# A change to a kernel

A Trainium2 kernel in raw Bass. Each change is traced through the code before it is run; then its result is given, and at the end why.

## The inputs

The reference program's inputs, by name, type and shape:

~~~text
L0_attn_x: float32 [4, 1024, 256]
L0_attn_wq: float32 [256, 256]
L0_attn_bq: float32 [256]
L0_attn_wk: float32 [256, 256]
L0_attn_bk: float32 [256]
L0_attn_wv: float32 [256, 256]
L0_attn_bv: float32 [256]
L0_attn_wo: float32 [256, 256]
L0_attn_bo: float32 [256]
L0_ffn_wqkv: float32 [2, 256, 1536]
L0_ffn_q_scale: float32 [2, 64]
L0_ffn_k_scale: float32 [2, 64]
L0_ffn_wo: float32 [2, 512, 256]
L0_ffn_ln_g: float32 [2, 256]
L0_ffn_ln_b: float32 [2, 256]
L0_ffn_w1: float32 [2, 256, 1364]
L0_ffn_b1: float32 [2, 1364]
L0_ffn_w2: float32 [2, 682, 256]
L0_ffn_b2: float32 [2, 256]
~~~

## The kernel

This version passes the check below. Parts that the changes do not touch are left out, as marked.

~~~python
# ... lines 1 to 4 stand in the diff
F32 = mybir.dt.float32
F32R = mybir.dt.float32r
BF16 = mybir.dt.bfloat16
ALU = mybir.AluOpType
ACT = mybir.ActivationFunctionType
AX = mybir.AxisListType
P = 128
B, T, D = 4, 1024, 256
KD = D // P
NT = T // P
CH = 512
NC = T // CH
TC = CH // P
H1, HD1 = 16, 16
HG = 4
NG = H1 // HG
GF = HG * HD1
VW = 32
# ... lines 23 to 25 left out
INNER = H2 * HD2
HID = int(D * 4 * 2 / 3)
QK_SCALE = 8.0
HT = -(-HID // P)
# ... lines 30 to 33 left out
WCOLS = DOWN0 + HT * D
# ... lines 35 to 38 left out
def as_float(ap):
    return ap.bitcast(F32)
class Count:
    def __init__(self, sem, per, credit=0):
        self.sem, self.per, self.credit = sem, per, credit
    def of(self, iteration, item):
        return iteration * self.per + (item + 1 + self.credit)
# ... lines 46 to 48 left out
def prepare(nc, x_all, ident, neg_half, passed, a):
    with ExitStack() as ctx:
        sb = lambda name, shape, dt=F32: ctx.enter_context(nc.sbuf_tensor(name, shape, dt))
        ps = lambda name, shape: ctx.enter_context(nc.psum_tensor(name, shape, F32))
        sem = lambda name: ctx.enter_context(nc.semaphore(name))
# ... lines 54 to 64 left out
        xn_t = sb("xn_t", [P, KD, T])
# ... lines 66 to 73 left out
        x_in = sem("x_in")
# ... lines 75 to 84 left out
        v_ready = Count(sem("v_ready"), NT, 8)
# ... lines 86 to 97 left out
        def _(sp):
            def load_x(b):
                if b >= 1:
                    sp.wait_ge(x_in, 16 * b)
                sp.dma_start(x_all[:, b * NT:(b + 1) * NT, :],
                             a["x"][b].rearrange("(t p) d -> p t d", p=P)).then_inc(x_in, 16)
# ... lines 104 to 140 left out
        def _(dve):
# ... lines 142 to 148 left out
            def statistics(b, tiles):
                dve.wait_ge(x_in, b * 16 + 16)
# ... lines 151 to 163 left out
            def normalise(b, t):
                dve.wait_ge(turned_ready.sem, turned_ready.of(b, t - 2))
                dve.tensor_scalar(xn[:, t % 2, :], x_all[:, bass.ds(b * NT + t, 1), :], mean[:, t:t + 1],
                                  rstd[:, t:t + 1], ALU.subtract, ALU.mult).then_inc(xn_ready.sem, 1)
            def copy_v(b, t):
                dve.wait_ge(v_ready.sem, v_ready.of(b, t))
# ... lines 170 to 176 left out
            def mid_low(b, i):
# ... lines 178 to 180 left out
                dve.tensor_tensor(parts[:, i % 4, 2, :], rest[:, i % 4, :], parts[:, i % 4, 1, :],
                                  ALU.subtract).then_inc(low_ready.sem, 1)
            def batch(b, more):
                for t in range(TC):
                    copy_v(b, t)
                for i in range(NI):
                    if i == TC:
# ... lines 188 to 190 left out
                        if more:
                            take_over(b + 1)
                    if i < TC:
                        normalise(b, TC + i)
                        if more:
# ... lines 196 to 198 left out
                    elif more:
# ... lines 200 to 215 left out
        def _(pool):
# ... lines 217 to 223 left out
            def batch(b, more):
                for i in range(NI):
                    if more and i == TC:
# ... lines 227 to 229 left out
                    pool.tensor_tensor(rest[:, i % 4, :], full[:, i % 4, :], parts[:, i % 4, 0, :],
                                       ALU.subtract).then_inc(rest_ready.sem, 1)
# ... lines 232 to 236 left out
        def _(act):
# ... lines 238 to 240 left out
            def copy_turned(b, t):
                act.wait_ge(turned_ready.sem, turned_ready.of(b, t))
                act.wait_ge(qk_ready.sem, qk_ready.of(b, (t // TC + 1) * 2 * KD - 1 - NI))
                act.copy(xn_t[:, :, t * P:(t + 1) * P],
# ... lines 245 to 251 left out
            def batch(b, more):
                for i in range(NI):
# ... lines 254 to 256 left out
                    elif more:
# ... lines 258 to 264 left out
        def _(pe):
            pe.sem_inc(turned_ready.sem, turned_ready.credit)
            pe.sem_inc(v_ready.sem, v_ready.credit)
# ... lines 268 to 274 left out
            def project_v(b, t):
# ... lines 276 to 280 left out
                mm.then_inc(v_ready.sem, 1)
# ... lines 282 to 288 left out
            def batch(b, more):
                for i in range(NI):
# ... lines 291 to 296 left out
                    elif more:
# ... lines 298 to 305 left out
NS = len(SETS)
DIAGONAL = [n for n, (c, kt) in enumerate(SETS) if kt >= c * TC]
def first_query(c, kt):
    return max(0, kt - c * TC) * P
PIECES = [(qt, k0, min(CH, (qt + 1) * P - k0)) for qt in range(NT) for k0 in range(0, (qt + 1) * P, CH)]
NP = len(PIECES)
SHIFT = 2
SLOTS = 4
# ... lines 314 to 316 left out
def beside():
    columns = [CH - first_query(*SETS[n]) for n in range(NS) for h in range(HG)]
    pieces, shift, taken, upto, i = [], {}, 0, 0, 0
    for at, cols in enumerate(columns):
        upto += cols * 1.08
        first = i
# ... lines 323 to 329 left out
        pieces.append(i - first)
    return pieces, shift
PIECES_AT, SHIFT_AT = beside()
def causal_attention(nc, x_all, ident, ident_b, causal_b, passed, a):
    with ExitStack() as ctx:
        sb = lambda name, shape, dt=F32: ctx.enter_context(nc.sbuf_tensor(name, shape, dt))
        ps = lambda name: ctx.enter_context(nc.psum_tensor(name, [P, CH], F32))
        sem = lambda name: ctx.enter_context(nc.semaphore(name))
        q_stack = sb("q_stack", [P, SLOTS, HG, T], BF16)
        k_stack = sb("k_stack", [P, SLOTS, HG, T], BF16)
        v_sb = sb("v_sb", [P, SLOTS, NT, HG * VW])
# ... lines 341 to 349 left out
        w_high = sb("w_high", [P, WCOLS])
# ... lines 351 to 353 left out
        PIECE = WCOLS // 4
# ... lines 355 to 357 left out
        s_ps = [ps(f"s_ps{i}") for i in range(3)]
        o_ps, ot_ps = ps("o_ps"), ps("ot_ps")
        shift_ps = ot_ps
        def count(name, items, credit=0):
            return Count(sem(name), SLOTS * items, credit)
# ... lines 363 to 365 left out
        pv_done = count("pv_done", NS, 3)
# ... lines 367 to 382 left out
        def groups(eng, group, first):
            first((0, 0))
# ... lines 385 to 398 left out
        def _(sp):
            for c in range(NC):
                sp.sem_inc(att_stored[c], 16)
            def load(g):
                slot = g % SLOTS
                if g >= SLOTS:
                    sp.wait_ge(pv_done.sem, when(pv_done, (g // SLOTS - 1, slot), NS, NS - 1))
                for r, (qp, kp) in enumerate(TERMS):
                    for stack, which, part in ((q_stack, 0, qp), (k_stack, 1, kp)):
                        sp.dma_start(stack[r * HD1:(r + 1) * HD1, slot, :, :],
                                     a["qk_scratch"][which, g, part].rearrange("(h d) t -> d h t", d=HD1))\
                            .then_inc(stack_in[slot], 16)
                sp.dma_start(v_sb[:, slot], a["v_scratch"][g]).then_inc(stack_in[slot], 16)
# ... lines 412 to 415 left out
            def spread_shift(g, half):
                sp.wait_ge(shift_copied.sem, when(shift_copied, (g // SLOTS, g % SLOTS), 2, half))
                for part in range(SHIFT):
                    sp.dma_start(q_stack[STK + part:STK + part + 1, g % SLOTS, half * HALF:(half + 1) * HALF, :],
                                 shift_sb[part * HALF * NT:(part + 1) * HALF * NT, half, :]).then_inc(shift_in[half], 16)
            def load_ffn_weights(l):
# ... lines 422 to 425 left out
                dmas = [(up[:, :, 0:whole], w1[:, :, 0:whole]),
# ... lines 427 to 431 left out
                for dst, src in dmas:
                    sp.dma_start(dst, src).then_inc(w_in, 16)
            def store_ffn_weights(l):
                sp.wait_ge(w_low_done.sem, w_low_done.of(l, 3))
                for part, tile in enumerate((w_high, w_raw)):
                    sp.dma_start(a["ffn_weights"][l, part], tile[:, :]).then_inc(w_stored, 16)
# ... lines 438 to 465 left out
        def _(pe):
            for c in (pv_done, shift_ready):
# ... lines 468 to 470 left out
            def score_piece(group, i):
                slot, h, (qt, k0, kw) = group[1], i // NP, PIECES[i % NP]
                pe.wait_ge(piece_done.sem, when(piece_done, group, NP * HG, i - 3))
                last = k0 + kw == (qt + 1) * P
                mm = pe.matmul(s_ps[i % 3][:, 0:kw], q_stack[0:STK, slot, h, qt * P:(qt + 1) * P],
                               k_stack[0:STK, slot, h, k0:k0 + kw], start=True, stop=not last)
                if last:
                    mm = pe.matmul(s_ps[i % 3][:, kw - P:kw], ident_b[:, :], causal_b[:, :], start=False, stop=True)
# ... lines 479 to 493 left out
            def add_values(group, n):
# ... lines 495 to 502 left out
                for h in range(HG):
                    mm = pe.matmul(o_ps[h * VW:(h + 1) * VW, q0:CH], v_sb[:, slot, kt, h * VW:(h + 1) * VW],
                                   probs[:, n % 3, h, q0:CH], start=kt == 0, stop=kt == (c + 1) * TC - 1,
                                   tile_position=(0, h * VW))
                mm.then_inc(pv_done.sem, 1)
# ... lines 508 to 512 left out
            def first(group):
# ... lines 514 to 552 left out
            groups(pe, group_work, first)
        @block.scalar
        def _(act):
            for c in (exp_done, o_copied):
                act.sem_inc(c.sem, c.credit)
            def copy_shift(group, half):
                act.wait_ge(shift_ready.sem, when(shift_ready, group, 2, half))
                act.copy(shift_sb[:, half, :], shift_ps[0:SR, 0:P]).then_inc(shift_copied.sem, 1)
            def exponential(group, i):
                n, h = i // HG, i % HG
                q0 = first_query(*SETS[n])
                if h == 0:
                    act.wait_ge(pv_done.sem, when(pv_done, group, NS, n - 3))
                act.wait_ge(st_ready.sem, when(st_ready, group, NS * HG, i))
                act.activation(probs[:, n % 3, h, q0:CH], st_ps[i % 3][:, q0:CH], ACT.Exp).then_inc(exp_done.sem, 1)
            def copy_output(group, c):
                act.wait_ge(pv_done.sem, when(pv_done, group, NS, (NS if c else TC) - 1))
                act.copy(o_sb[:, c, :], o_ps[:, :]).then_inc(o_copied.sem, 1)
            def high_parts(l):
# ... lines 572 to 574 left out
                for i in range(4):
                    cols = slice(i * PIECE, (i + 1) * PIECE)
                    act.copy(as_fast(w_high[:, cols]), w_raw[:, cols]).then_inc(w_high_done.sem, 1)
            def first(group):
# ... lines 579 to 594 left out
            groups(act, group_work, first)
        @block.vector
        def _(dve):
            for c in (piece_done, att_ready):
                dve.sem_inc(c.sem, c.credit)
            def reduce_piece(group, i):
                h, (qt, k0, kw) = i // NP, PIECES[i % NP]
                dve.wait_ge(s_ready.sem, when(s_ready, group, NP * HG, i))
                dve.tensor_reduce(piece_negmax[:, h, i % NP:i % NP + 1], s_ps[i % 3][:, 0:kw], AX.X, ALU.max,
# ... lines 604 to 606 left out
            def join(group, half):
                h = slice(half * HALF, (half + 1) * HALF)
# ... lines 609 to 616 left out
                dve.tensor_tensor(negmax_parts[:, half, 1], negmax[:, h, :], negmax_parts[:, half, 0],
                                  ALU.subtract).then_inc(parts_done.sem, 1)
# ... lines 619 to 627 left out
            def first(group):
# ... lines 629 to 643 left out
            groups(dve, group_work, first)
        @block.gpsimd
        def _(pool):
# ... lines 647 to 654 left out
            def low_parts(l):
                for i in range(4):
                    cols = slice(i * PIECE, (i + 1) * PIECE)
                    pool.wait_ge(w_high_done.sem, w_high_done.of(l, i))
                    pool.tensor_tensor(as_fast(w_raw[:, cols]), w_raw[:, cols], w_high[:, cols], ALU.subtract)\
# ... lines 660 to 674 left out
def project_causal(nc, x_all, ident, neg_half, passed, a):
    with ExitStack() as ctx:
        sb = lambda name, shape, dt=F32: ctx.enter_context(nc.sbuf_tensor(name, shape, dt))
        ps = lambda name: ctx.enter_context(nc.psum_tensor(name, [P, CH], F32))
        sem = lambda name: ctx.enter_context(nc.semaphore(name))
        count = lambda name, credit=0, per=NT: Count(sem(name), per, credit)
# ... lines 681 to 780 left out
        def _(act):
            for c in (att_t_ready, xt_copied):
                act.sem_inc(c.sem, c.credit)
            def copy_att(b, t):
                act.wait_ge(at_ready.sem, at_ready.of(b, t))
                act.wait_ge(y_ready.sem, y_ready.of(b, t - 2))
                act.copy(att_t[:, t % 2], at_ps[t % 2][:, 0:D].rearrange("p (k t) -> p k t", k=KD))\
                   .then_inc(att_t_ready.sem, 1)
            def copy_xt(b, t):
# ... lines 790 to 792 left out
                act.copy(xn_t[:, c, :, (t % TC) * P:(t % TC + 1) * P],
# ... lines 794 to 814 left out
        def _(dve):
# ... lines 816 to 829 left out
            def normalise(b, t):
                dve.wait_ge(rstd_ready.sem, rstd_ready.of(b, t))
                dve.wait_ge(xt_ready.sem, xt_ready.of(b, t - 2))
                dve.tensor_scalar(xn[:, t % 2, :], x1[:, t % 4, :], mean_var[:, t % 4, 0:1], rstd[:, t % 4:t % 4 + 1],
                                  ALU.subtract, ALU.mult).then_inc(xn_ready.sem, 1)
# ... lines 835 to 839 left out
PAIRS = H2 // 2
PW = 2 * WIN
WPC = CH // WIN
UNITS = NT * PAIRS
GROUPS = UNITS // 2
# ... lines 845 to 850 stand in the diff
LAST = DEPTH * B - 1
def place(u, h):
    q = u % PAIRS
    return q // 2 * 2 + h, q % 2
def layers(nc, ident, neg_half, passed, a):
    with ExitStack() as ctx:
        sb = lambda name, shape, dt=F32: ctx.enter_context(nc.sbuf_tensor(name, shape, dt))
        sem = lambda name: ctx.enter_context(nc.semaphore(name))
        count = lambda name, per, credit=0: Count(sem(name), per, credit)
        qkv_ps = ctx.enter_context(nc.psum_tensor("qkv_ps", [P, 3 * CH], F32))
        turn_ps, s0, s1, pt_ps, o_ps = [ctx.enter_context(nc.psum_tensor(n, [P, CH], F32))
                                        for n in ("turn_ps2", "s2_ps0", "s2_ps1", "pt_ps2", "o_ps2")]
        q_ps, v_ps, s_ps = qkv_ps[:, 0:2 * CH], qkv_ps[:, 2 * CH:3 * CH], (s0, s1)
# ... lines 864 to 870 stand in the diff
        w_down = lambda part, j, m: w_ffn[:, part, DOWN0 + j * D + m * P:DOWN0 + j * D + (m + 1) * P]
        b_up = sb("b_up", [P, 2, HT])
# ... lines 873 to 877 left out
        band = sb("band", [P, PW])
        x_in = sb("x_in", [P, KD, T + 1])
        x_mid = sb("x_mid", [P, KD, T + 1])
        squares = sb("squares", [P, 2 * INNER])
        inv_norm = sb("inv_norm", [P, 2 * H2])
        sum_sq = sb("sum_sq", [P, 2, 2 * H2])
        qn = sb("qn", [P, 2 * INNER])
# ... lines 885 to 898 stand in the diff
        rstd = sb("rstd2", [P, NT])
        hn = sb("hn", [P, TC, D])
# ... lines 901 to 907 left out
        parts_in = sem("parts_in")
        qkv_go = count("qkv_go", 1)
# ... lines 910 to 915 stand in the diff
        q_ready = count("q_ready", NT)
        v_ready = count("v_ready2", NT, 1)
# ... lines 918 to 936 left out
        pv_done = count("pv_done2", GROUPS, 2)
        o_copied = count("o_copied2", NT, 1)
        wo_ready = count("wo_ready", NC * KD, 4)
# ... lines 940 to 960 left out
        fin_stored = sem("fin_stored")
        block = ctx.enter_context(nc.Block())
# ... lines 963 to 969 stand in the diff
                             (head_scale[:, j + 1, 0:half], a[name][l, half:HD2].partition_broadcast(P)),
                             (head_scale[:, j + 1, half:HD2], a[name][l, 0:half].partition_broadcast(P))]
                for dst, src in dmas:
                    sp.dma_start(dst, src).then_inc(qkv_weights_in, 16)
                return 16 * len(dmas)
            def load_ffn_weights(l):
                dmas = [(w_out[:, :, :], a["wo2"][l].rearrange("(k p) n -> p k n", p=P))]
                for j in range(2):
                    whole = a["b1"][l, j * HID:j * HID + (HT - 1) * P]
                    rest = a["b1"][l, j * HID + (HT - 1) * P:(j + 1) * HID]
                    dmas += [(b_up[:, j, 0:HT - 1], whole.rearrange("(k p) -> p k", p=P)),
                             (b_up[j * GL:j * GL + HL, j, HT - 1:HT], rest.rearrange("(p k) -> p k", k=1))]
                dmas += [(dst[:, :], a[name][l].rearrange("(k p) -> p k", p=P))
                         for dst, name in ((b_down, "b2"), (ln_g, "ln_g"), (ln_b, "ln_b"))]
                for dst, src in dmas:
                    sp.dma_start(dst, src, allow_slow_non_contiguous=True).then_inc(ffn_weights_in, 16)
                return 16 * len(dmas)
            def load_x(it):
# ... lines 988 to 990 left out
                for k in range(KD):
                    sp.dma_start(x_in[:, k, k:k + T], a["xt_scratch"][it % B, k]).then_inc(x_loaded, 16)
# ... lines 993 to 1012 left out
            sp.sem_inc(qkv_go.sem, 1)
# ... lines 1014 to 1016 left out
            for it in range(DEPTH * B):
# ... lines 1018 to 1021 left out
                sp.sem_inc(ffn_go.sem, 1)
                if it > B:
                    store_fin(it - 1, 1)
# ... lines 1025 to 1031 stand in the diff
                    load_tables()
                    sp.wait_ge(mid_ready.sem, mid_ready.of(it, NC * KD - 1))
                    load_x(it + 1)
# ... lines 1035 to 1037 left out
                    sp.sem_inc(qkv_go.sem, 1)
# ... lines 1039 to 1057 left out
        def _(pe):
            for c in (v_ready, turned, s_ready, pt_ready, pv_done, wo_ready, back_ready):
                pe.sem_inc(c.sem, c.credit)
# ... lines 1061 to 1075 stand in the diff
                    mm.then_inc(v_ready.sem, 1)
            def final_tiles(it, c, j, bank):
                pe.wait_ge(out_ready.sem, out_ready.of(it, (c + 1) * KD - 1))
# ... lines 1079 to 1084 left out
            def turn(it, w, j):
# ... lines 1086 to 1091 left out
                for p in range(PAIRS):
                    mm = pe.transpose(turn_ps[:, p * P:(p + 1) * P],
                                      rot_c[:, j * INNER + p * P:j * INNER + (p + 1) * P], ident[:, :])
                mm.then_inc(turned.sem, 1)
            def scores(it, g):
                w = 2 * g // PAIRS
                pe.wait_ge(turn_copied.sem, turn_copied.of(it, 2 * w + 1))
# ... lines 1099 to 1112 stand in the diff
                    pe.wait_ge(ffn_go.sem, ffn_go.of(it, 0))
                    pe.wait_ge(qn_ready.sem, qn_ready.of(it, NT - 1))
                if c == 1 and m == 0:
                    pe.wait_ge(hn_t_ready.sem, hn_t_ready.of(it, KD - 1))
# ... lines 1117 to 1123 stand in the diff
                for t in range(TC):
                    for k in range(KD):
# ... lines 1126 to 1136 left out
            def up(it, c, j):
# ... lines 1138 to 1151 left out
                for bank, tile, rows in outs:
                    steps = [(k, w, h) for k in range(KD) for w, h in PARTS]
                    for n, (k, w, h) in enumerate(steps):
                        mm = pe.matmul(up_pair(c, j)[bank][0:rows, :], w_up(w, k, tile)[:, 0:rows], hn_t[:, h, k, :],
                                       start=n == 0, stop=n == len(steps) - 1)
                mm.then_inc(up_ready.sem, 1)
            def attention(it):
                def turn_probs(u):
                    w = u // PAIRS
# ... lines 1161 to 1169 left out
                def spread_sums(w):
                    pe.wait_ge(inv_sum.sem, inv_sum.of(it, w))
                    pe.wait_ge(turn_copied.sem, turn_copied.of(it, 2 * min(w + 2, NT - 1) + 1))
                    for p in range(PAIRS):
                        for side in range(2):
                            mm = pe.matmul(turn_ps[side * HD2:(side + 1) * HD2, p * P:(p + 1) * P],
                                           inv_total[:, w % 2, p, side:side + 1].to_broadcast([P, HD2]), ident[:, :],
                                           start=True, stop=True, tile_position=(0, side * HD2))
                    mm.then_inc(spread.sem, 1)
                def values(g):
                    w = 2 * g // PAIRS
# ... lines 1181 to 1184 left out
                    if 2 * g % PAIRS == 0:
                        pe.wait_ge(o_copied.sem, o_copied.of(it, w - 1))
                    for h in range(2):
                        for kt in range(0 if w else 1, 2):
                            for u in (2 * g, 2 * g + 1):
                                p, side = place(u, h)
                                head = 2 * p + side
                                mm = pe.matmul(o_ps[side * HD2:(side + 1) * HD2, p * P:(p + 1) * P],
                                               v_sb[:, (w - 1 + kt) % VR, head * HD2:(head + 1) * HD2],
                                               p_t[:, u % 4, h, kt, :], start=kt == (0 if w else 1), stop=kt == 1,
                                               tile_position=(0, side * HD2))
                    mm.then_inc(pv_done.sem, 1)
                for u in range(UNITS + 3):
                    w, p = u // PAIRS, u % PAIRS
# ... lines 1199 to 1204 left out
                    if it > B and u == 1:
                        final_tiles(it - 1, 1, 0, o_ps)
# ... lines 1207 to 1209 left out
                    if u >= PAIRS + 2 and (u - 2) % PAIRS == 0:
                        spread_sums((u - 2) // PAIRS - 1)
                    if p >= 1 and w + AHEAD < NT:
                        project(it, w + AHEAD, p - 1)
# ... lines 1214 to 1223 left out
            def feed_forward(it, more):
                def down(c, m):
                    pe.wait_ge(hidden_split.sem, hidden_split.of(it, (c + 1) * HT - 2))
                    steps = [(j, w, h) for j in range(HT) for w, h in PARTS]
                    for n, (j, w, h) in enumerate(steps):
                        rows = P if j < HT - 1 else HL
                        if n == (HT - 1) * len(PARTS):
                            pe.wait_ge(hidden_split.sem, hidden_split.of(it, (c + 1) * HT - 1))
                        mm = pe.matmul(pair[c][m][:, :], w_down(w, j, m)[0:rows], hidden[0:rows, h, j, :],
                                       start=n == 0, stop=n == len(steps) - 1)
                    mm.then_inc(down_ready.sem, 1)
                def project_next(w):
                    if more:
                        for part in range(3):
                            project(it + 1, w, part)
                def turn_next(j):
                    if more:
# ... lines 1241 to 1264 left out
                if it >= B:
                    if more:
# ... lines 1267 to 1272 left out
                if more:
# ... lines 1274 to 1276 left out
                if not more:
                    for j in range(2):
                        final_tiles(it, 1, j, ln_ps[j])
            for w in range(AHEAD):
                for part in range(3):
                    project(0, w, part)
# ... lines 1283 to 1290 left out
            feed_forward(LAST, False)
        @block.scalar
# ... lines 1293 to 1303 stand in the diff
                act.copy(v_sb[:, w % VR, :], v_ps).then_inc(v_copied.sem, 1)
            def copy_turned(it, w, j):
# ... lines 1306 to 1312 stand in the diff
                if u % PAIRS == 0:
                    act.wait_ge(inv_sum.sem, inv_sum.of(it, w - 2))
                for h in range(2):
                    act.wait_ge(s_masked.sem, s_masked.of(it, 2 * u + h))
                    act.activation(p_sb[:, u % 4, h, k0:PW], p_sb[:, u % 4, h, k0:PW], ACT.Exp, scale=-1.0,
# ... lines 1318 to 1325 left out
            def attention(it):
                def copy_probs(u):
                    k0 = 0 if u // PAIRS else 1
                    act.wait_ge(pt_ready.sem, pt_ready.of(it, u))
                    act.wait_ge(pv_done.sem, pv_done.of(it, u // 2 - 2))
                    act.copy(p_t[:, u % 4, :, k0:2, :],
                             pt_ps[:, :].rearrange("p (h k t) -> p h k t", h=2, k=2)[:, :, k0:2, :])\
# ... lines 1333 to 1341 stand in the diff
                    if 2 <= u < UNITS + 2:
                        copy_probs(u - 2)
                    if EARLY <= u < UNITS:
# ... lines 1345 to 1350 stand in the diff
                        copy_v(it, w + AHEAD)
                    if u >= PAIRS + 2 and (u - 2) % PAIRS == 0:
                        copy_output((u - 2) // PAIRS - 1)
                    if u == NORM_AT + 6:
                        scale_norm(it, 0)
            def feed_forward(it, more):
# ... lines 1357 to 1364 left out
                def high(c, j):
# ... lines 1366 to 1369 left out
                    act.copy(hidden[0:rows, 0, j, :], gate[0:rows, (c * HT + j) % GS, :]).then_inc(hidden_high.sem, 1)
                for j in range(HT):
# ... lines 1372 to 1377 stand in the diff
                    square(it + 1, 0)
                    copy_v(it + 1, 0)
                for j in range(HT):
# ... lines 1381 to 1386 stand in the diff
                        copy_turned(it + 1, 0, 0)
                    if more and j == 2:
                        copy_turned(it + 1, 0, 1)
                high(1, HT - 1)
                if more:
                    square(it + 1, 2)
                    copy_v(it + 1, 2)
# ... lines 1394 to 1401 stand in the diff
                    copy_turned(0, 0, 1)
            for u in range(EARLY):
# ... lines 1404 to 1410 left out
        def _(pool):
            for c in (scaled_tables, clamped, cos_ready, rot_ready):
                pool.sem_inc(c.sem, c.credit)
            pool.memset(x_in[:, 1, 0:1], 0.0).then_inc(pads, 1)
            pool.memset(x_mid[:, 1, 0:1], 0.0).then_inc(pads, 1)
            pool.memset(band[:, :], 0.0).then_inc(pads, 1)
            pool.wait_ge(pads, 3)
            pool.affine_select(out=band[:, 0:WIN], in_=band[:, 0:WIN], compare_op=ALU.is_ge, fill=BIG, base=0,
                               pattern=[[1, WIN]], channel_multiplier=-1).then_inc(pads, 1)
            pool.affine_select(out=band[:, WIN:PW], in_=band[:, WIN:PW], compare_op=ALU.is_ge, fill=BIG, base=0,
                               pattern=[[-1, WIN]], channel_multiplier=1).then_inc(pads, 1)
# ... lines 1422 to 1433 left out
            def rotate(it, w):
                pool.wait_ge(qn_ready.sem, qn_ready.of(it, w))
                pool.wait_ge(turned.sem, turned.of(it, 2 * w - 1))
                heads = lambda t, j: t[:, j * INNER:(j + 1) * INNER].rearrange("p (h d) -> p h d", h=H2)
# ... lines 1438 to 1444 left out
            def deviations(it, c):
                t = slice(c * TC, (c + 1) * TC)
# ... lines 1447 to 1450 left out
            def first_windows(it):
                scale_tables(it)
                for w in range(AHEAD):
                    norms(it, w)
                    if w < AHEAD - 1:
                        rotate(it, w)
            def attention(it):
                for w in range(NT):
                    if w + 2 < NT:
                        rotate(it, w + 2)
                    if w + AHEAD < NT:
                        norms(it, w + AHEAD)
                deviations(it, 0)
            def feed_forward(it, more):
                deviations(it, 1)
                if more:
                    first_windows(it + 1)
            def load_ffn_weights(l):
                for part in range(2):
                    pool.dma_start(w_ffn[:, part, :], a["ffn_weights"][l, part]).then_inc(parts_in, 16)
# ... lines 1471 to 1485 left out
        def _(dve):
            for c in (qn_ready, sin_ready, s_masked, inv_sum, mid_ready, hn_t_split, hidden_ready, hidden_split, out_ready):
# ... lines 1488 to 1493 stand in the diff
                dve.tensor_reduce(sum_sq[:, 0, :], heads(squares[:, :]), AX.X, ALU.add).then_inc(summed.sem, 1)
            def unit_vectors(it, w):
# ... lines 1496 to 1500 left out
            def times_sin(it, w):
# ... lines 1502 to 1506 left out
                for j in range(2):
                    src = heads(qn[:, j * INNER:(j + 1) * INNER])
                    dst = heads(rot_s[:, j * INNER:(j + 1) * INNER])
                    for to in range(2):
                        o, i = slice(to * half, (to + 1) * half), slice((1 - to) * half, (2 - to) * half)
                        dve.tensor_tensor(dst[:, :, o], src[:, :, i], turn_by[:, w, 2 * j + 1, o].unsqueeze(1)
                                          .to_broadcast([P, H2, half]), ALU.mult).then_inc(sin_ready.sem, 1)
            def mask_scores(it, u):
                k0 = 0 if u // PAIRS else WIN
                for h in range(2):
# ... lines 1517 to 1519 left out
                    dve.tensor_tensor_reduce(p_sb[:, u % 4, h, k0:PW], s_ps[u % 2][:, h * PW + k0:(h + 1) * PW],
                                             band[:, k0:PW], 1.0, BIG, ALU.add, ALU.min,
                                             negmax[:, u % 4, h:h + 1]).then_inc(s_masked.sem, 1)
            def residual(it, c, m):
                dve.wait_ge(wo_ready.sem, wo_ready.of(it, c * KD + m))
# ... lines 1525 to 1527 left out
                s = slice(m + c * CH, m + (c + 1) * CH)
                dve.tensor_tensor(x_mid[:, m, s], ln_ps[m], x_in[:, m, s], ALU.add).then_inc(mid_ready.sem, 1)
# ... lines 1530 to 1539 left out
            def normalise(it, c, half):
# ... lines 1541 to 1543 left out
                for t in range(c * TC + 2 * half, c * TC + 2 * half + 2):
                    dve.tensor_scalar(hn[:, t % TC, :], tile(t), mean_var[:, t, 0:1], rstd[:, t:t + 1],
                                      ALU.subtract, ALU.mult).then_inc(hn_ready.sem, 1)
            def split_norm(it, c):
                for k in range(KD):
                    dve.wait_ge(hn_t_ready.sem, hn_t_ready.of(it, c * KD + k))
                    dve.tensor_tensor(hn_t[:, 1, k, :], full_t(k), as_float(hn_t[:, 0, k, :]), ALU.subtract)\
# ... lines 1551 to 1557 left out
            def attention(it):
                def invert_sums(w):
                    dve.wait_ge(exp_done.sem, exp_done.of(it, 2 * (w + 1) * PAIRS - 1))
                    if w >= 2:
                        dve.wait_ge(spread.sem, spread.of(it, w - 2))
                    dve.reciprocal(inv_total[:, w % 2], total[:, w % 2]).then_inc(inv_sum.sem, 1)
# ... lines 1564 to 1574 stand in the diff
                        mask_scores(it, u)
                    if u >= PAIRS + 1 and (u - 1) % PAIRS == 0:
                        invert_sums((u - 1) // PAIRS - 1)
                    if u >= PAIRS + 3 and (u - 3) % PAIRS == 0:
                        scale_output((u - 3) // PAIRS - 1)
                    if it > B and u in (1, 3):
                        final_add(it - 1, 1, u // 2, turn_ps if u // 2 else o_ps)
# ... lines 1582 to 1593 left out
            def feed_forward(it, more):
# ... lines 1595 to 1600 left out
                def low(c, j):
                    rows = P if j < HT - 1 else HL
                    dve.wait_ge(hidden_high.sem, hidden_high.of(it, c * HT + j))
                    dve.tensor_tensor(hidden[0:rows, 1, j, :], gate[0:rows, (c * HT + j) % GS, :],
                                      as_float(hidden[0:rows, 0, j, :]), ALU.subtract).then_inc(hidden_split.sem, 1)
                def output(c, m):
                    dve.wait_ge(down_ready.sem, down_ready.of(it, c * KD + m))
                    s = slice(m + c * CH, m + (c + 1) * CH)
# ... lines 1609 to 1612 left out
                for j in range(HT):
# ... lines 1614 to 1616 left out
                    if j == 1:
                        statistics(it, 1, 0)
                        statistics(it, 1, 1)
# ... lines 1620 to 1625 stand in the diff
                if more:
                    sums(it + 1, 0)
                output(0, 1)
                if more:
                    unit_vectors(it + 1, 0)
                for j in range(HT):
                    if j:
                        low(1, j - 1)
                    gated(1, j)
                    if it >= B and j in (1, 4):
# ... lines 1636 to 1641 stand in the diff
                        unit_vectors(it + 1, 1)
                    if more and j == 4:
                        times_sin(it + 1, 1)
                low(1, HT - 1)
                if more:
# ... lines 1647 to 1649 left out
                if more:
                    mask_scores(it + 1, 1)
                output(1, 1)
# ... lines 1653 to 1660 stand in the diff
            for u in range(EARLY):
                mask_scores(0, u)
# ... lines 1663 to 1669 left out
        sb = lambda name, shape, dt=F32: ctx.enter_context(nc.sbuf_tensor(name, shape, dt))
# ... lines 1671 to 1696 left out
def rotary_tables():
# ... lines 1698 to 1700 left out
    t = np.arange(T, dtype=f)
    angle = t[:, None] * inv_freq[None, :]
    base = ((half + f(0.4 * HD2)) / f(1.4 * HD2)).astype(f)
    power = ((t - f(T // 2)) / f(WIN // 2)).astype(f)
# ... lines 1705 to 1710 left out
_NAMES = {"x": "L0_attn_x", "wq": "L0_attn_wq", "bq": "L0_attn_bq", "wk": "L0_attn_wk", "bk": "L0_attn_bk",
          "wv": "L0_attn_wv", "bv": "L0_attn_bv", "wo": "L0_attn_wo", "bo": "L0_attn_bo", "wqkv": "L0_ffn_wqkv",
          "q_scale": "L0_ffn_q_scale", "k_scale": "L0_ffn_k_scale", "wo2": "L0_ffn_wo", "ln_g": "L0_ffn_ln_g",
          "ln_b": "L0_ffn_ln_b", "w1": "L0_ffn_w1", "b1": "L0_ffn_b1", "w2": "L0_ffn_w2", "b2": "L0_ffn_b2"}
def kernel(**inputs):
    import concourse.bacc as bacc
    from concourse.bass_utils import run_bass_kernel_spmd
# ... lines 1718 to 1723 left out
    scratch = {"v_scratch": ([B * NG, P, NT, HG * VW], F32), "qk_scratch": ([2, B * NG, 3, GF, T], BF16),
               "att_scratch": ([B * NG, T, GF], F32), "x1_scratch": ([B, T, D], F32), "xt_scratch": ([B, KD, P, T], F32),
# ... lines 1726 to 1728 left out
    a["out"] = nc.dram_tensor("out", [B, T, D], F32, kind="ExternalOutput").ap()
# ... lines 1730 to 1732 left out
~~~

## The check

Each version is built for the chip and then run in the instruction-level simulator with its race detector on. The run must end, and the outputs must be finite and agree with the reference within bounds. A version can fail by a data race, a semaphore race, a deadlock, NaN or inf, wrong values, a read of memory that it has not written, or a refusal by the build. The simulator fills memory that was never written with NaN and refuses most reads of bytes that still belong to an earlier tile.

## Change 1, to the kernel above

~~~diff
--- before.py
+++ after.py
@@ -1,4 +1,5 @@
 import concourse.bass as bass
+import itertools
 import numpy as np
 from concourse import mybir
 from contextlib import ExitStack
@@ -845,6 +846,8 @@
 AHEAD = 3
 PARTS = ((0, 0), (0, 1), (1, 0))
 GS = 4
+XR = 2
+KR = 4
 EARLY = 2
 VR = 6
 OUT_AT, NORM_AT = 5 * PAIRS + 1, 6 * PAIRS
@@ -864,7 +867,8 @@
         ln_ps = (qkv_ps[:, 0:CH], qkv_ps[:, CH:2 * CH])
         pair = ((s0, s1), (pt_ps, o_ps))
         up_pair = lambda c, j: pair[(c + j) % 2]
-        w_qkv = sb("w_qkv", [P, KD, 3 * INNER])
+        w_qkv = sb("w_qkv", [P, 2, KD, 3 * INNER], F32R)
+        x_parts = sb("x_parts", [P, XR, 2, KD, P], F32R)
         w_out = sb("w_out", [P, INNER // P, D])
         w_ffn = sb("w_ffn", [P, 2, WCOLS], F32R)
         w_up = lambda part, k, tile: w_ffn[:, part, (k * UT + tile) * P:(k * UT + tile + 1) * P]
@@ -885,14 +889,15 @@
         rot_c = sb("rot_c", [P, 2 * INNER])
         rot_s = sb("rot_s", [P, 2 * INNER])
         q_t = sb("q_t", [P, 2, PAIRS, P])
-        k_t = sb("k_t", [P, PAIRS, T])
+        k_t = sb("k_t", [P, PAIRS, KR * P])
         v_sb = sb("v_tok", [P, VR, INNER])
+        raw_w = v_sb[:, :, :].rearrange("p r n -> p (r n)").rearrange("p (k n) -> p k n", k=KD)
         p_sb = sb("p_sb", [P, 4, 2, PW])
         negmax = sb("negmax2", [P, 4, 2])
         total = sb("total", [P, 2, PAIRS, 2])
         inv_total = sb("inv_total", [P, 2, PAIRS, 2])
         p_t = sb("p_t", [P, 4, 2, 2, P])
-        o_t = sb("o_t", [P, PAIRS, T])
+        o_t = sb("o_t", [P, PAIRS, CH])
         stats = sb("stats2", [P, NT, 6])
         mean_var = sb("mean_var2", [P, NT, 2])
         var_eps = sb("var_eps2", [P, NT])
@@ -910,6 +915,10 @@
         tables_go = count("tables_go", 1)
         ffn_go = count("ffn_go", 1)
         x_loaded = sem("x_loaded")
+        w_high = count("wq_high", 3 * KD)
+        w_low = count("wq_low", 3 * KD)
+        x_high = count("x_high", NT)
+        x_low = count("x_low", NT)
         tables_in = sem("tables_in")
         pads = sem("pads")
         scaled_tables = count("scaled_tables", 1, 1)
@@ -963,7 +972,7 @@
         @block.sync
         def _(sp):
             def load_qkv_weights(l):
-                dmas = [(w_qkv[:, :, :], a["wqkv"][l].rearrange("(k p) n -> p k n", p=P))]
+                dmas = [(raw_w, a["wqkv"][l].rearrange("(k p) n -> p k n", p=P))]
                 half = HD2 // 2
                 for j, name in ((0, "q_scale"), (2, "k_scale")):
                     dmas += [(head_scale[:, j, :], a[name][l].partition_broadcast(P)),
@@ -1025,7 +1034,7 @@
                 if it >= B:
                     load_x1(it, 0)
                 if layer_ends:
-                    sp.wait_ge(v_ready.sem, v_ready.of(it, NT - 1))
+                    sp.wait_ge(pv_done.sem, pv_done.of(it, GROUPS - 1))
                     load_qkv_weights(1)
                 if it < LAST:
                     sp.wait_ge(rot_ready.sem, rot_ready.of(it, NT - 1))
@@ -1061,15 +1070,20 @@
             pe.wait_ge(pads, 3)
             def project(it, w, part):
                 if w == 0 and part == 0:
-                    pe.wait_ge(qkv_go.sem, qkv_go.of(it, 0))
                     pe.wait_ge(hn_t_ready.sem, hn_t_ready.of(it, -1))
+                if w == 0 and it % B == 0:
+                    pe.wait_ge(w_low.sem, w_low.of(it // B, (part + 1) * KD - 1))
+                if part == 0:
+                    pe.wait_ge(x_low.sem, x_low.of(it, w))
                 if part < 2:
                     pe.wait_ge(qn_ready.sem, qn_ready.of(it, w - 1))
                 else:
                     pe.wait_ge(v_copied.sem, v_copied.of(it, w - 1))
-                for k in range(KD):
-                    mm = pe.matmul(qkv_ps[:, part * CH:(part + 1) * CH], x_in[:, k, w * P:(w + 1) * P],
-                                   w_qkv[:, k, part * INNER:(part + 1) * INNER], start=k == 0, stop=k == KD - 1)
+                steps = [(k, wp, xp) for k in range(KD) for wp, xp in PARTS]
+                for n, (k, wp, xp) in enumerate(steps):
+                    mm = pe.matmul(qkv_ps[:, part * CH:(part + 1) * CH], x_parts[:, w % XR, xp, k, :],
+                                   w_qkv[:, wp, k, part * INNER:(part + 1) * INNER], start=n == 0,
+                                   stop=n == len(steps) - 1)
                 if part == 1:
                     mm.then_inc(q_ready.sem, 1)
                 if part == 2:
@@ -1099,14 +1113,19 @@
                 pe.wait_ge(s_masked.sem, s_masked.of(it, 4 * g - 1))
                 if g == 0:
                     pe.wait_ge(hidden_ready.sem, hidden_ready.of(it, -1))
-                k0 = max(0, w - 1) * P
-                for h in range(2):
+                first, last = max(0, w - 1), w
+                if first % KR < last % KR:
+                    runs = [(first, last + 1)]
+                else:
+                    runs = [(t, t + 1) for t in range(first, last + 1)]
+                for h, (t0, t1) in itertools.product(range(2), runs):
                     for u in (2 * g, 2 * g + 1):
                         p, side = place(u, h)
                         r = slice(side * HD2, (side + 1) * HD2)
-                        mm = pe.matmul(s_ps[side][:, (h + 1) * PW - ((w + 1) * P - k0):(h + 1) * PW],
-                                       q_t[r, w % 2, p, :], k_t[r, p, k0:(w + 1) * P], start=True, stop=True)
-                        if h:
+                        to = (h + 1) * PW - (w + 1 - t0) * P
+                        mm = pe.matmul(s_ps[side][:, to:to + (t1 - t0) * P], q_t[r, w % 2, p, :],
+                                       k_t[r, p, t0 % KR * P:(t0 % KR + t1 - t0) * P], start=True, stop=True)
+                        if h and t1 == w + 1:
                             mm.then_inc(s_ready.sem, 1)
             def project_out(it, c, m):
                 if c == 0 and m == 0:
@@ -1117,7 +1136,7 @@
                 pe.wait_ge(o_scaled.sem, o_scaled.of(it, (c + 1) * WPC - 1))
                 for k in range(INNER // P):
                     mm = pe.matmul(ln_ps[m], w_out[:, k, m * P:(m + 1) * P],
-                                   o_t[:, k, c * CH:(c + 1) * CH], start=k == 0, stop=k == INNER // P - 1)
+                                   o_t[:, k, :], start=k == 0, stop=k == INNER // P - 1)
                 mm.then_inc(wo_ready.sem, 1)
             def tokens_first(it, c):
                 pe.wait_ge(mid_ready.sem, mid_ready.of(it, (c + 1) * KD - 1))
@@ -1293,11 +1312,26 @@
         def _(act):
             for c in (squared, v_copied, turn_copied, pt_copied, o_copied, hn_t_ready):
                 act.sem_inc(c.sem, c.credit)
+            act.wait_ge(pads, 3)
             def square(it, w):
                 act.wait_ge(q_ready.sem, q_ready.of(it, w))
                 act.wait_ge(clamped.sem, clamped.of(it, w - 1))
                 act.activation(squares[:, :], q_ps, ACT.Square).then_inc(squared.sem, 1)
+            def high_weights(l):
+                act.wait_ge(qkv_go.sem, qkv_go.of(l * B, 0))
+                for part in range(3):
+                    for k in range(KD):
+                        cols = slice(part * INNER, (part + 1) * INNER)
+                        act.copy(w_qkv[:, 0, k, cols], raw_w[:, k, cols]).then_inc(w_high.sem, 1)
+            def high_x(it, w):
+                if w == 0:
+                    act.wait_ge(qkv_go.sem, qkv_go.of(it, 0))
+                if it or w >= XR:
+                    act.wait_ge(v_ready.sem, v_ready.of(it, w - XR))
+                act.copy(x_parts[:, w % XR, 0], x_in[:, :, w * P:(w + 1) * P]).then_inc(x_high.sem, 1)
             def copy_v(it, w):
+                if w == 0 and it % B == 0:
+                    act.wait_ge(w_low.sem, w_low.of(it // B, 3 * KD - 1))
                 act.wait_ge(v_ready.sem, v_ready.of(it, w))
                 if w >= VR:
                     act.wait_ge(pv_done.sem, pv_done.of(it, (w - VR + 2) * PAIRS // 2 - 1))
@@ -1306,7 +1340,7 @@
                 act.wait_ge(turned.sem, turned.of(it, 2 * w + j))
                 if j == 0:
                     act.wait_ge(s_ready.sem, s_ready.of(it, (w - 1) * PAIRS - 1))
-                dst = q_t[:, w % 2, :, :] if j == 0 else k_t[:, :, w * P:(w + 1) * P]
+                dst = q_t[:, w % 2, :, :] if j == 0 else k_t[:, :, w % KR * P:(w % KR + 1) * P]
                 act.copy(dst, turn_ps[:, :].rearrange("p (h t) -> p h t", h=PAIRS)).then_inc(turn_copied.sem, 1)
             def exponentials(it, u):
                 w, k0 = u // PAIRS, 0 if u // PAIRS else WIN
@@ -1333,9 +1367,9 @@
                        .then_inc(pt_copied.sem, 1)
                 def copy_output(w):
                     act.wait_ge(pv_done.sem, pv_done.of(it, (w + 1) * PAIRS // 2 - 1))
-                    if w == 0:
-                        act.wait_ge(wo_ready.sem, wo_ready.of(it, -1))
-                    act.copy(o_t[:, :, w * P:(w + 1) * P], o_ps[:, :].rearrange("p (h t) -> p h t", h=PAIRS))\
+                    if w % WPC == 0:
+                        act.wait_ge(wo_ready.sem, wo_ready.of(it, w // WPC * KD - 1))
+                    act.copy(o_t[:, :, w % WPC * P:(w % WPC + 1) * P], o_ps[:, :].rearrange("p (h t) -> p h t", h=PAIRS))\
                        .then_inc(o_copied.sem, 1)
                 for u in range(UNITS + 3):
                     w, p = u // PAIRS, u % PAIRS
@@ -1345,6 +1379,8 @@
                         exponentials(it, u)
                     if p < 2 and w + 1 < NT:
                         copy_turned(it, w + 1, p)
+                    if p == 1 and w + AHEAD + 1 < NT:
+                        high_x(it, w + AHEAD + 1)
                     if p == 2 and w + AHEAD < NT:
                         square(it, w + AHEAD)
                     if p == 3 and w + AHEAD < NT:
@@ -1372,6 +1408,11 @@
                     if j:
                         high(0, j - 1)
                     gelu(0, j)
+                    if more and j == 4:
+                        if it == B - 1:
+                            high_weights(1)
+                        for w in range(XR):
+                            high_x(it + 1, w)
                 high(0, HT - 1)
                 scale_norm(it, 1)
                 if more:
@@ -1381,6 +1422,8 @@
                     if j:
                         high(1, j - 1)
                     gelu(1, j)
+                    if more and j in (0, 2):
+                        high_x(it + 1, XR + j // 2)
                     if more and j == 1:
                         square(it + 1, 1)
                         copy_v(it + 1, 1)
@@ -1394,8 +1437,13 @@
                 if more:
                     for u in range(EARLY):
                         exponentials(it + 1, u)
+            high_weights(0)
+            for w in range(XR):
+                high_x(0, w)
             for w in range(AHEAD):
                 square(0, w)
+                if w + XR <= AHEAD:
+                    high_x(0, w + XR)
                 copy_v(0, w)
                 if w == 0:
                     copy_turned(0, 0, 0)
@@ -1488,6 +1536,17 @@
                 dve.sem_inc(c.sem, c.credit)
             dve.wait_ge(pads, 5)
             heads = lambda t: t.rearrange("p (h d) -> p h d", d=HD2)
+            def low_weights(l):
+                for part in range(3):
+                    for k in range(KD):
+                        cols = slice(part * INNER, (part + 1) * INNER)
+                        dve.wait_ge(w_high.sem, w_high.of(l, part * KD + k))
+                        dve.tensor_tensor(w_qkv[:, 1, k, cols], raw_w[:, k, cols], as_float(w_qkv[:, 0, k, cols]), ALU.subtract)\
+                           .then_inc(w_low.sem, 1)
+            def low_x(it, w):
+                dve.wait_ge(x_high.sem, x_high.of(it, w))
+                dve.tensor_tensor(x_parts[:, w % XR, 1], x_in[:, :, w * P:(w + 1) * P],
+                                  as_float(x_parts[:, w % XR, 0]), ALU.subtract).then_inc(x_low.sem, 1)
             def sums(it, w):
                 dve.wait_ge(squared.sem, squared.of(it, w))
                 dve.wait_ge(clamped.sem, clamped.of(it, w - 1))
@@ -1564,11 +1623,13 @@
                 def scale_output(w):
                     dve.wait_ge(spread.sem, spread.of(it, w))
                     dve.wait_ge(o_copied.sem, o_copied.of(it, w))
-                    window = o_t[:, :, w * P:(w + 1) * P]
+                    window = o_t[:, :, w % WPC * P:(w % WPC + 1) * P]
                     dve.tensor_tensor(window, turn_ps[:, :].rearrange("p (h t) -> p h t", h=PAIRS), window, ALU.mult)\
                        .then_inc(o_scaled.sem, 1)
                 for u in range(UNITS + 4):
                     w, p = u // PAIRS, u % PAIRS
+                    if p == 2 and w + AHEAD + 1 < NT:
+                        low_x(it, w + AHEAD + 1)
                     if p == 3 and w + AHEAD < NT:
                         sums(it, w + AHEAD)
                     if EARLY <= u < UNITS:
@@ -1620,6 +1681,11 @@
                     if j == 2:
                         normalise(it, 1, 0)
                         normalise(it, 1, 1)
+                    if more and j == 5:
+                        if it == B - 1:
+                            low_weights(1)
+                        for w in range(XR):
+                            low_x(it + 1, w)
                 low(0, HT - 1)
                 split_norm(it, 1)
                 output(0, 0)
@@ -1636,6 +1702,8 @@
                         final_add(it, 0, j // 4, turn_ps)
                     if more and j == 0:
                         times_sin(it + 1, 0)
+                    if more and j in (1, 3):
+                        low_x(it + 1, XR + j // 2)
                     if more and j == 2:
                         sums(it + 1, 1)
                     if more and j == 3:
@@ -1653,8 +1721,13 @@
                 if not more:
                     for j in range(2):
                         final_add(it, 1, j, ln_ps[j])
+            low_weights(0)
+            for w in range(XR):
+                low_x(0, w)
             for w in range(AHEAD):
                 sums(0, w)
+                if w + XR <= AHEAD:
+                    low_x(0, w + XR)
                 if w < AHEAD - 1:
                     unit_vectors(0, w)
                     times_sin(0, w)
~~~

### Trace

1. The hunks, in order.
- Import: `itertools` is added.
- Constants: `XR = 2`, `KR = 4`.
- Buffers: `w_qkv` becomes `[P, 2, KD, 3*INNER]` F32R, and `x_parts` `[P, 2, 2, KD, P]` F32R is new. `k_t` shrinks to four tiles and `o_t` to CH columns. `raw_w` is a view of all of `v_sb`.
- Semaphores: four new counts, `wq_high`, `wq_low` (6 per layer), `x_high`, `x_low` (8 per iteration).
- SP: weights load into `raw_w`; at a layer end it waits `pv_done` instead of `v_ready`.
- PE: `project` uses three part products and new waits. `scores` splits into runs. `project_out` reads all of `o_t`.
- ACT: adds the pads wait, `high_weights`, `high_x` and a `w_low` wait in `copy_v`. The `k_t` and `o_t` slots wrap.
- DVE: `low_weights`, `low_x` and their calls; the `o_t` slot wraps.

2. Shapes. `INNER` is 512: the `o_t` rearrange gives PAIRS = 4 from 512 columns, and p < PAIRS with P = 2*HD2. HID = 682, so HT = 6. `raw_w` has 6*512 = 3072 columns, equal to KD*1536.
Space: +12288 for `w_qkv`, +4096 for `x_parts`, -8192 for `k_t`, -8192 for `o_t`. The net is 0 bytes, so space closes.

3. Legality. Both operands of the new matmul are F32R. Their writers are `act.copy` and `dve.tensor_tensor` with F32R outputs, the same form as `split_norm`, whose products feed `up`. The output is 512 fp32 columns, one bank. The group has six steps, start at n = 0 and stop at n = 5, with nothing else in that bank between. The dropped low*low term is tiny, so values hold.

4. Who writes `raw_w` before its reads? `high_weights(l)` waits `qkv_go.of(l * B, 0)`: 1 for layer 0, 5 for layer 1. PE took the same release before reading loaded weights. `low_weights` waits `w_high.of(l, part*KD + k)`, hence the same load.
Can `copy_v` overwrite `raw_w` too soon? For w = 0 of iterations 0 and 4 it waits `w_low.of(it // B, 5)`, 6 or 12, after every DVE read. ACT's own reads precede through `w_high`. Later `copy_v` calls follow on the same queue.

5. Can the layer 1 load overwrite live values? SP waits `pv_done.of(it, GROUPS - 1)`, the last `values` group. PE matmuls complete in program order (the Trainium skill's TensorE page), so all V reads and all `project(it, ...)` reads of `w_qkv` are over. ACT's overwrite of `w_qkv[:, 0]` and DVE's of part 1 follow through `qkv_go` and `w_high`.

6. The `x_parts` ring. `v_ready` has credit 1. `high_x(0, 2)` waits v_ready >= 2, which is project(0,0,2) done. `high_x(it+1, 0)` waits (it+1)*8, the value of (it, 6), the last user of slot 0. w = 1 waits for (it, 7). `low_x` writes part 1 only after `x_high`, so it inherits this. PE waits `x_low.of(it, w)` at part 0, and that covers both parts.
Order of items: start 0,1 then 2,3. Feed-forward issues 0,1 at j = 4, then 2 and 3 at second-loop j = 0 and 2. Attention issues 4 to 7. No item is missed or doubled, on ACT or on DVE.

7. `x_in`. The pad column is written by Pool; ACT now waits `pads, 3`, and DVE waits 5. `load_x(it + 1)` follows `mid_ready` of item 3. That DVE instruction follows `low_x(it, 7)`, itself after `x_high`, so no reader remains. The removed PE wait on `qkv_go` is replaced by the chain qkv_go, x_high, x_low.

8. Could the start deadlock? ACT runs `high_weights(0)`, two `high_x`, `square(0,0)`. DVE runs `low_weights(0)`, two `low_x`, `sums(0,0)`. PE needs w_low 2, 4, 6 and x_low 1. ACT then takes `high_x(0,2)`, needing only v_ready of window 0. DVE's `low_x(0,2)` needs only that. project(0,1,0) needs `qn_ready` of window 0, which DVE issues after it. This proceeds.

9. Could feed-forward deadlock, PE asking for `x_low(it+1,0)` before `up(0,5)`? `low_x` follows gated(0,5) on DVE. project(it+1,0,0) already waits `hn_t_ready.of(it+1, -1)`, the end of `scale_norm(it, 1)`, and ACT issues that after gelu(0,5) and high(0,5). PE must therefore have queued up(0,5) first.
For window 2, `x_low` comes at second-loop j = 1, while project(it+1,2,0) already waits `qn_ready` of window 1, produced at j = 3. `high_x(2)` and `high_x(3)` follow `copy_v` of windows 0 and 1, which waited for the same `v_ready`.
At j = 4 ACT waits `qkv_go.of(it+1, 0)`. SP needs `mid_ready` item 3, and `statistics(it, 1, 0)` at j = 1 places that residual earlier. SP's lines 1035 to 1037 are left out.

10. Attention, window w: ACT's `high_x(w+4)` at p = 1 needs v_ready of w+2, issued by PE in window w-1. `low_x(w+4)` at p = 2 serves PE in window w+1. Last trip w = 3, item 7. No cycle.

11. The `k_t` ring. `copy_turned(w, 0)` waits `s_ready.of(it, (w-1)*4 - 1)`, so windows to w-2 are scored. The old tile w-4 was last read in window w-3. Across iterations w = 0 waits for item 27 of the previous one, window 6; slot 0 held tile 4, last read in window 5. w = 1 waits for all. It closes.

12. `scores` by hand. w = 0: runs [(0,1)], to = 128 + 256h, width 128. w = 1: run (0,2), to = 256h, width 256. w = 4: 3 < 0 is false, so runs (3,4) and (4,5). The first reads columns 384:512 into 256h, the second 0:128 into 256h + 128. w = 7: run (6,8), columns 256:512.
Is there one increment per unit? `if h and t1 == w + 1` fires once for each u, on the last matmul into its bank. Each side keeps its own bank, so row tiles do not share one. Nothing accumulates, so two starts in one bank do no harm.

13. The `o_t` ring. Window 4 overwrites slot 0; `copy_output(4)` waits `wo_ready.of(it, 1)`, both `project_out(it, 0, m)`. Those wait `o_scaled` of window 3. Window 0 waits for item -1, all of the previous iteration.
Is there a cycle? ACT reaches this at u = 22. `OUT_AT` is 21 on PE, before `values` of window 5 can ask for `o_copied` of window 4 near u = 24. `project_out` needs `qn_ready` of window 7, and project(it,w+3,0) at p = 1 implies unit vectors of w+2 early in window w, here window 5. The exact place of m = 1 is in lines 1214 to 1223, left out. The printed constants leave room but do not prove it.

14. Weighing. Every printed wait covers its buffer, and the space sum is unchanged. The riskiest new access is the weight load over `v_sb`, closed by `pv_done.of(it, GROUPS - 1)` and by `w_low.of(it // B, 3 * KD - 1)` in `copy_v`. The residual risk is a deadlock at `copy_output(4)` through an unprinted position. The forecast is a pass.

Verdict before the run: it passes the check (chance of passing: 86 in 100).

### Result

The version passed the check. It also gave the right result on a Trainium2 chip.

## Why change 1 passed

A near version deadlocked:

~~~text
DeadlockException: Deadlock detected!
simulate(): machine quiescent with 18 timeline(s) still parked — deadlock:
  Core 0: DVE waits for ACT, ACT waits for DVE.
  Core 0: DVE is stuck at I-26124 (TensorTensor, kernel.py:1549): x_high (Sem190) is 4 and must be >= 5. ACT I-21781 (TensorCopy, kernel.py:1331) would add 1, but comes 4 instructions after I-21774, where ACT is stuck; 59 more instructions would add to it.
  Core 0: ACT is stuck at I-21774 (Activation, kernel.py:1351): s_masked (Sem209) is 12 and must be >= 13. DVE I-29992 (ISA, kernel.py
~~~

From that version to this one:

~~~diff
--- before.py
+++ after.py
@@ -1380,6 +1380,6 @@
                     if p < 2 and w + 1 < NT:
                         copy_turned(it, w + 1, p)
-                    if p == 0 and w + AHEAD < NT:
-                        high_x(it, w + AHEAD)
+                    if p == 1 and w + AHEAD + 1 < NT:
+                        high_x(it, w + AHEAD + 1)
                     if p == 2 and w + AHEAD < NT:
                         square(it, w + AHEAD)
@@ -1423,7 +1423,6 @@
                         high(1, j - 1)
                     gelu(1, j)
-                    if more and j == 0:
-                        for w in range(XR, AHEAD):
-                            high_x(it + 1, w)
+                    if more and j in (0, 2):
+                        high_x(it + 1, XR + j // 2)
                     if more and j == 1:
                         square(it + 1, 1)
@@ -1443,7 +1442,7 @@
                 high_x(0, w)
             for w in range(AHEAD):
-                if w >= XR:
-                    high_x(0, w)
                 square(0, w)
+                if w + XR <= AHEAD:
+                    high_x(0, w + XR)
                 copy_v(0, w)
                 if w == 0:
@@ -1630,6 +1629,6 @@
                 for u in range(UNITS + 4):
                     w, p = u // PAIRS, u % PAIRS
-                    if p == 0 and w + AHEAD < NT:
-                        low_x(it, w + AHEAD)
+                    if p == 2 and w + AHEAD + 1 < NT:
+                        low_x(it, w + AHEAD + 1)
                     if p == 3 and w + AHEAD < NT:
                         sums(it, w + AHEAD)
@@ -1704,7 +1703,6 @@
                     if more and j == 0:
                         times_sin(it + 1, 0)
-                    if more and j == 1:
-                        for w in range(XR, AHEAD):
-                            low_x(it + 1, w)
+                    if more and j in (1, 3):
+                        low_x(it + 1, XR + j // 2)
                     if more and j == 2:
                         sums(it + 1, 1)
@@ -1728,7 +1726,7 @@
                 low_x(0, w)
             for w in range(AHEAD):
-                if w >= XR:
-                    low_x(0, w)
                 sums(0, w)
+                if w + XR <= AHEAD:
+                    low_x(0, w + XR)
                 if w < AHEAD - 1:
                     unit_vectors(0, w)
~~~

The easiest place to break was the exchange between ACT and DVE in attention. ACT's `exponentials(it, u)` waits `s_masked.of(it, 2 * u + h)`, and it stands ahead of `high_x` in the body. DVE's `low_x` stands ahead of `mask_scores(it, u)`.

The near version put both at `p == 0` of the same window. In its trip u = 0 the guard `EARLY <= u` skips both the exponentials and the masks, so item 3 passed and x_high reached 4. At u = 4, DVE's `low_x(0, 4)` needed x_high 5. ACT would add that only after `exponentials(0, 4)`, which needed a mask that DVE issues after `low_x`. The message names this pair: x_high 4 against 5, s_masked 12 against 13. The value 13 fits u = 4, h = 0 if the unprinted credit is 4 (likely).

Here `if p == 1 and w + AHEAD + 1 < NT` places `high_x` at u = 4w + 1, and DVE's `if p == 2` places `low_x` at u = 4w + 2. Before `high_x`, ACT needs masks only up to u = 4w + 1, and DVE issues all of those before `low_x`. The deciding rule comes from the code and the message: each queue runs in order, so a producer must not sit behind a wait on what its consumer issues later.

The trace in hindsight. The forecast was right. The step nearest the decision was 10, which places `high_x` at p = 1 and `low_x` at p = 2 but closes with "No cycle" after tracing only v_ready and the PE. It never sets `exponentials` against `mask_scores`, the pair that deadlocked nearby. One inference in step 13 is false: it takes `project(it,w+3,0)` in window 5 to imply the unit vectors of window 7, but the guard `w + AHEAD < NT` ends those calls at w = 4, and the last one implies only window 6. The recount agrees: 16384 bytes added and 16384 removed, v_ready 2, items 4 to 7, item 27 in window 6, `copy_output(4)` at u = 22.

Steps 9 and 13 rested partly on left-out lines: SP's lines and the residual's place in 9, the place of m = 1 in 13. The pass settles their doubts about deadlock, and the chip run gave the right result.

To carry over. When a change adds a two-engine producer and consumer to loops where those engines already wait on each other, write both queues' order for one unrolled trip past the guards, and check that the producer stands behind no wait that the consumer's engine satisfies only after its own new wait.
